# A change to a kernel

A Trainium2 kernel in raw Bass. Each change is traced through the code before it is run; then its result is given, and at the end why.

## The inputs

From the reference program:

~~~python
kernel_name = 'mk_decoder_postln_d1_seqx_r8_4365b9'
~~~

The reference program's inputs, by name, type and shape:

~~~text
x: float32 [8, 128, 128]
ctx_1024: float32 [8, 77, 128]
L0_attn_w_qkv: float32 [128, 3072]
L0_attn_w_conv: float32 [16, 1, 13, 1]
L0_attn_w_fc: float32 [1024, 128]
L0_attn_b_fc: float32 [128]
L0_ffn_gate_w: float32 [128, 8]
L0_ffn_w1: float32 [8, 128, 512]
L0_ffn_b1: float32 [8, 512]
L0_ffn_w2: float32 [8, 512, 128]
L0_ffn_b2: float32 [8, 128]
~~~

## The kernel

This version passes the check below. Parts that the changes do not touch are left out, as marked.

~~~python
from contextlib import ExitStack
import concourse.bass as bass
from concourse import mybir
F32 = mybir.dt.float32
U32 = mybir.dt.uint32
ALU = mybir.AluOpType
ACT = mybir.ActivationFunctionType
AX_X = mybir.AxisListType.X
P = 128
B, N, D = 8, 128, 128
H, DH = 16, 64
M = 32
L = N // M
ITERS = 6
K = 13
S = 77
E, F = 8, 512
FK = F // P
PAIRS = H // 2
HG = H // 4
# ... lines 21 to 23 left out
NB = B * N // P + E - 1
EPS = 1e-5
BANK = 512
# ... lines 27 to 31 left out
GG_SCALAR = tuple(h for h in range(H) if h not in GG_VECTOR)
# ... lines 33 to 38 stand in the diff
        r -= (((r - 7) * r + 15) * r - 13) / ((3 * r - 14) * r + 15)
    return r, r - 7, 13 / r
ROOT, QB, QA = cubic_factors()
def program(nc, x, ctx_in, w_qkv, w_conv, w_fc, b_fc, gate_w, w1, b1, w2, b2, out):
    ctx = ExitStack()
    with ctx:
        def sb(name, shape, dtype=F32):
            return ctx.enter_context(nc.sbuf_tensor(name, shape, dtype))
        def sem(name):
            return ctx.enter_context(nc.semaphore(name))
        bank = [ctx.enter_context(nc.psum_tensor(f"bank{i}", [P, BANK], F32)) for i in range(8)]
        ident = sb("ident", [P, P])
        eye_a = sb("eye_a", [P, M])
# ... lines 52 to 58 stand in the diff
        NV = sb("NV", [P, H, D])
        qkl = sb("qkl", [P, PAIRS, 2, B * M])
        GG = sb("GG", [P, B, 2, H, M])
        A1 = sb("A1", [P, B, H, M])
        E3 = sb("E3", [P, B, HG, N])
        E3T = sb("E3T", [P, 2, BANK])
        YT = sb("YT", [P, 2, BANK])
        A2 = sb("A2", [P, GROUPS, M])
        A2T = sb("A2T", [P, GROUPS, M])
        V = sb("V", [P, GROUPS, 2, M])
        MM = sb("MM", [P, GROUPS, 2, M])
        GB = sb("GB", [P, GROUPS, M])
# ... lines 71 to 95 stand in the diff
        U = gg_flat[:, 4096:8192].rearrange("p (b g d) -> p b g d", b=B, g=HG)
        CT = A1[:].rearrange("p b h m -> p (b h m)").rearrange("p (b g n) -> p b g n", b=B, g=HG)
        xTr = GB[:].rearrange("p g m -> p (g m)").rearrange("p (b n) -> p b n", b=B)
        R = E3
        v_flat = V[:].rearrange("p g w m -> p (g w m)")
        gx = v_flat[0:S, 0:1024].rearrange("p (b n) -> p b n", b=B)
        w2s = E3[:].rearrange("p b g n -> p (b g n)").rearrange("p (e k d) -> p e k d", e=E, k=FK)
# ... lines 103 to 108 stand in the diff
        slot_no = E3T[:].rearrange("p s c -> p (s c)")[:, 0:NS * P]
        chosen = [A1[:].rearrange("p b h m -> p (b h m)")[:, BANK * n:BANK * n + NS * P] for n in range(2, 8)]
        chosen += [YT[:, n, 0:NS * P] for n in range(2)]
# ... lines 112 to 120 left out
        in_wfc, in_ctx, in_taps, in_bfc = sem("in_wfc"), sem("in_ctx"), sem("in_taps"), sem("in_bfc")
        in_ffn, in_b1, taps_out, in_T = sem("in_ffn"), sem("in_b1"), sem("taps_out"), sem("in_T")
# ... lines 123 to 125 left out
        ve, ac = sem("vector_step"), sem("scalar_step")
# ... lines 127 to 136 left out
        ctxT_mm, ctxT_ready, b1T_ready = sem("ctxT_mm"), sem("ctxT_ready"), sem("b1T_ready")
# ... lines 138 to 147 left out
        U_mm, U_vector, U_scalar = sem("U_mm"), sem("U_vector"), sem("U_scalar")
# ... lines 149 to 164 stand in the diff
        up_mm, h_ready, down_mm, ys_ready = sem("up_mm"), sem("h_ready"), sem("down_mm"), sem("ys_ready")
# ... lines 166 to 169 left out
        xs_dram = nc.dram_tensor("sorted_tokens", (NB * P, ROW), F32)
        toeplitz = bass.AP(padded, 0, [[1, P], [2 * P - 1, H], [1, N]])
        cols = {}
        at = 0
        for name, n in (("mx2", GROUPS), ("rs2", GROUPS), ("cs", GROUPS), ("rows", GROUPS), ("peak", 2), ("pk", 2),
# ... lines 175 to 186 stand in the diff
        steps = ITERS * CH
# ... lines 188 to 197 left out
        def _(sp):
            sp.dma_start(x_sb[:], x.rearrange("b n d -> n b d")).then_inc(in_x, 16)
            sp.dma_start(wqkv[:, 0:1024], w_qkv[:, 0:1024]).then_inc(in_wq, 16)
            sp.dma_start(wqkv[:, 1024:2048], w_qkv[:, 1024:2048]).then_inc(in_wk, 16)
            sp.dma_start(wqkv[:, 2048:3072], w_qkv[:, 2048:3072]).then_inc(in_wv, 16)
# ... lines 203 to 210 stand in the diff
            sp.dma_start(Tt[:], toeplitz).then_inc(in_T, 16)
            sp.dma_start(gw[:], gate_w).then_inc(in_gate, 16)
            sp.dma_start(w1s[:], w1.rearrange("e d f -> d e f")).then_inc(in_ffn, 16)
            sp.wait_ge(U_mm, B)
            sp.dma_start(w2s, w2.rearrange("e (k p) d -> p e k d", k=FK)).then_inc(in_ffn, 16)
            sp.wait_ge(attn_mm, 2)
            sp.dma_start(b2s, b2.rearrange("(a e) d -> a e d", a=1).broadcast_to([P, E, D])).then_inc(in_ffn, 16)
            sp.wait_ge(xs_zero, 1 + NB)
            sp.dma_start(slot_rows(xs_dram), xs).then_inc(xs_cleared, 16)
            sp.wait_ge(xs_sent, 16 * B)
            for n, (lo, hi) in enumerate(LOADS):
                sp.dma_start(xs[:, lo:hi, :], slot_rows(xs_dram)[:, lo:hi, :]).then_inc(xs_loaded[n], 16)
            sp.wait_ge(rows_sent, 16 * NB)
# ... lines 224 to 231 stand in the diff
                                    pattern=[[-1, P]], channel_multiplier=1).then_inc(ident_ready, 1)
            nc.gpsimd.memset(tapr[:], 0.0).then_inc(taps_zero, 1)
            nc.gpsimd.memset(ones[:], 1.0).then_inc(const_ready, 1)
            for e in range(E):
# ... lines 236 to 242 stand in the diff
                nc.gpsimd.memset(block_no[:, j:j + 1], float(j)).then_inc(route_const, 1)
# ... lines 244 to 251 stand in the diff
            nc.gpsimd.tensor_copy(tapr[:, first:first + K], taps[:, ::-1]).then_inc(taps_rev, 1)
            pool.wait_ge(taps_rev, 1)
            nc.gpsimd.tensor_scalar(tapr[:, P - 1:P], tapr[:, P - 1:P], 1.0, None, ALU.add).then_inc(taps_ready, 1)
            pool.wait_ge(ident_ready, 1)
            for q in range(4):
# ... lines 257 to 266 stand in the diff
                nc.gpsimd.tensor_scalar(V[:, 16 * n:16 * n + 16, 1, :], A2[:, 16 * n:16 * n + 16], stat("c"), None,
                                        ALU.mult).then_inc(W0_ready, 1)
            for b in range(B):
                pool.wait_ge(rsum3, b + 1)
                nc.gpsimd.tensor_tensor(E3[:, b], E3[:, b], stat("r3", HG * b, HG).unsqueeze(2)
                                        .broadcast_to([P, HG, N]), ALU.mult).then_inc(attn3_ready, 1)
# ... lines 273 to 290 left out
            for n in range(4):
                lo = 4 * (n % 2)
# ... lines 293 to 306 stand in the diff
                                        ).then_inc(slot_rstd, 1)
            slot_deviation(0)
            for j in range(NB):
                if j + 1 < NB:
                    slot_deviation(j + 1)
                pool.wait_ge(number_ready, B + 1 + sum(j >= lo for lo, _ in LOADS[1:]))
                pool.wait_ge(ys_ready, j + 1)
                nc.gpsimd.indirect_dma_start(out=out.rearrange("b n d -> (b n) d"),
                                             out_offset=bass.IndirectOffsetOnAxis(number_u[:, j:j + 1], 0),
# ... lines 316 to 318 left out
        def _(pe):
            mm, tr = nc.tensor.matmul, nc.tensor.transpose
# ... lines 321 to 337 left out
            def landmarks(p):
# ... lines 339 to 342 left out
                if p >= 6:
# ... lines 344 to 350 stand in the diff
                pe.wait_ge(qkl_odd, hg + 1)
# ... lines 352 to 396 left out
            def small_transposes():
                for b in range(B):
                    n = b // 4
# ... lines 400 to 407 stand in the diff
                    for q in range(4):
                        t = A2T[quad(q), g, :]
                        i = mm(bank[3 + n][quad(q), M * (g % 16):M * (g % 16) + M], t, t, start=True, stop=True)
# ... lines 411 to 562 left out
            def transposed(src, ready, n, done):
                for b in halves[n]:
                    pe.wait_ge(ready, b + 1)
                    i = tr(bank[n][:, N * (b % 4):N * (b % 4) + N], src[:, b, :], ident[:])
                i.then_inc(done, 1)
            def context_scores(n):
                pe.wait_ge(x1T_ready, n + 1)
                for b in halves[n]:
# ... lines 571 to 615 stand in the diff
                    tokens_transposed(s + 1)
                if s < NB:
                    pe.wait_ge(xsT_ready, s + 1)
                    pe.wait_ge(w1b_ready, s + 1)
                    if s >= 3:
                        pe.wait_ge(h_ready, FK * (s - 2))
                    for k in range(FK):
                        i = mm(bank[s % 3][:, P * k:P * k + P], w1b[:, s % 3, P * k:P * k + P], xsT[:, s, :],
                               start=True, stop=True)
                    i.then_inc(up_mm, 1)
                if s + NS < NB:
                    experts.append(pe.value_load(expert_u[0:1, s + NS:s + NS + 1], min_val=0, max_val=E - 1))
                if s >= 2:
                    j = s - 2
                    pe.wait_ge(h_ready, FK * (j + 1))
# ... lines 631 to 637 left out
        def _(act):
# ... lines 639 to 650 left out
            for n in range(2, 6):
                weights_transposed(n)
                if n in (4, 5):
                    i = n - 4
                    act.wait_ge(sim2_shift, i + 1)
                    nc.scalar.activation(A2[:, 16 * i:16 * i + 16], A2[:, 16 * i:16 * i + 16], ACT.Exp,
                                         scale=DH ** -0.5 / L / L).then_inc(sim2_exp, 1)
# ... lines 658 to 667 left out
            def small_transposes():
                for n in range(2):
                    act.wait_ge(ctxT_mm, n + 1)
# ... lines 671 to 676 stand in the diff
                act.wait_ge(c_ready, 1)
                nc.scalar.activation(V[:, 16 * n:16 * n + 16, 0, :],
                                     bank[3 + n][:].rearrange("p (g m) -> p g m", g=16),
                                     ACT.Copy, scale=stat("c")).then_inc(V_ready, 2)
            head_values(0, 4, 7)
            for s in range(B + 5):
# ... lines 683 to 685 left out
                if s < B:
# ... lines 687 to 689 left out
                    for g in range(HG):
                        nc.scalar.activation(E3[:, s, g, :], bank[5 + s % 2][:, N * g:N * g + N], ACT.Exp,
                                             bias=stat("nm3", HG * s + g, 1), scale=DH ** -0.5 / L,
# ... lines 693 to 725 left out
            def transposed(n, done, ready):
                act.wait_ge(done, n + 1)
                nc.scalar.copy(xTn[:, BANK * n:BANK * n + BANK], bank[n][:]).then_inc(ready, 1)
            def context_gelu(n):
                act.wait_ge(cs_mm, n + 1)
                nc.scalar.activation(gx[:, 4 * n:4 * n + 4, :], bank[2 + n][0:S, :].rearrange("p (b n) -> p b n", b=4),
                                     ACT.Gelu_apprx_tanh).then_inc(gx_ready, 1)
            nc.scalar.preload_act_table(ACT.Gelu_apprx_tanh)
            for b in U_SCALAR[0:4]:
# ... lines 735 to 750 stand in the diff
                nc.scalar.copy(xsT[:, j, :], bank[6 + j % 2][:, 0:P]).then_inc(xsT_ready, 1)
            act.wait_ge(sorted_mm, 1)
            nc.scalar.copy(xsT[:, 0:NS, :], bank[3][:, 0:NS * P].rearrange("p (j t) -> p j t", j=NS)).then_inc(xsT_ready, NS)
            for j in range(NB):
                if NS <= j + 1 < NB:
                    tokens_transposed(j + 1)
# ... lines 757 to 759 left out
                for k in range(FK):
                    nc.scalar.activation(hT[:, j % 3, P * k:P * k + P], bank[j % 3][:, P * k:P * k + P], ACT.Gelu,
                                         bias=b1T3[:, experts[j], k:k + 1]).then_inc(h_ready, 1)
        @block.vector
        def _(dve):
            v = nc.vector
            count = [0]
            def step(ins):
                ins.then_inc(ve, 1)
                count[0] += 1
            def settle():
                dve.wait_ge(ve, count[0])
# ... lines 772 to 807 left out
            step(v.tensor_reduce(stat("rows"), A2T[:], AX_X, ALU.add))
# ... lines 809 to 817 left out
            settle()
            step(v.tensor_tensor(stat("prod")[0:1, :], stat("pk", 0, 1)[0:1, :], stat("pk", 1, 1)[0:1, :], ALU.mult))
            settle()
            v.reciprocal(stat("cinv")[0:1, :], stat("prod")[0:1, :]).then_inc(cinv_ready, 1)
# ... lines 822 to 827 stand in the diff
                    step(v.tensor_reduce(stat("mx1", H * s, H), ps, AX_X, ALU.max))
                    dve.wait_ge(sim3_mm, s + 1)
                    step(v.tensor_reduce(stat("nm3", HG * s, HG),
                                         bank[5 + s % 2][:].rearrange("p (g n) -> p g n", g=HG), AX_X, ALU.max))
                    settle()
                    v.tensor_tensor(A1[:, s], ps, stat("mx1", H * s, H).unsqueeze(2).broadcast_to([P, H, M]),
                                    ALU.subtract).then_inc(sim1_shift, 1)
# ... lines 835 to 884 left out
# ... lines 885 to 984 stand in the diff
                v.tensor_copy(w1b[:, j % 3, :], w1s[:, experts[j], :]).then_inc(w1b_ready, 1)
            dve.wait_ge(in_ffn, 48)
            for j in range(3):
                first_weights(j)
            experts += [dve.value_load(expert_u[0:1, j:j + 1], min_val=0, max_val=E - 1) for j in range(NS, NB)]
            for s in range(1, NB + 3):
                for n, (lo, hi) in enumerate(LOADS):
                    if s == lo + 1:
                        dve.wait_ge(xs_loaded[n], 16)
                        v.tensor_copy(number_u[:, lo:hi], xs[:, lo:hi, D + 1]).then_inc(number_ready, 1)
# ... lines 995 to 1011 left out
                    v.tensor_scalar(ys[:, j - 1, :], yt[:, (j - 1) % 3, :], stat("mv", 2 * j - 2, 1),
                                    stat("rstd", j - 1, 1), ALU.subtract, ALU.mult).then_inc(ys_ready, 1)
# ... lines 1014 to 1019 left out
                    v.tensor_scalar(stat("sd", j, 1), stat("mv", 2 * j + 1, 1), EPS, None, ALU.add
                                    ).then_inc(slot_var, 1)
# ... lines 1022 to 1037 left out
~~~

## The check

Each version is built for the chip and then run in the instruction-level simulator with its race detector on. The run must end, and the outputs must be finite and agree with the reference within bounds. A version can fail by a data race, a semaphore race, a deadlock, NaN or inf, wrong values, a read of memory that it has not written, or a refusal by the build. The simulator fills memory that was never written with NaN and refuses most reads of bytes that still belong to an earlier tile.

## Change 1, to the kernel above

~~~diff
--- before.py
+++ after.py
@@ -33,6 +33,10 @@
 ROW = D + 2
 NS = 3
 LOADS = ((0, 2), (2, 6), (6, NB))
+HB = B // 2
+DE = D + E
+EARLY = 4
+XA_BANKS = (4, 6, 5, 7)
 def cubic_factors():
     r = 4.0
     for _ in range(60):
@@ -52,7 +56,6 @@
         ones = sb("ones", [1, P])
         x_sb = sb("x_sb", [P, B, D])
         xT = sb("xT", [P, B * N])
-        xl = sb("xl", [P, B * M])
         wqkv = sb("wqkv", [P, 3 * H * DH])
         WT = sb("WT", [P, 3, PAIRS, D])
         wfc = sb("wfc", [P, PAIRS, D])
@@ -71,25 +74,27 @@
         Tt = sb("Tt", [P, H, N])
         taps = sb("taps", [H, K])
         tapr = sb("tapr", [H, 2 * P - 1])
-        ctxn = sb("ctxn", [S, B, D])
+        ctxe = sb("ctxe", [S, B, DE])
+        res = sb("res", [P, 2 * DE])
         ctxT = sb("ctxT", [P, B, S])
-        bfc = sb("bfc", [P, D])
         xb = sb("xb", [P, B, D])
         gw = sb("gw", [P, E])
         w1s = sb("w1s", [P, E, F])
-        b1n = sb("b1n", [E * FK, P])
         b1T = sb("b1T", [P, E * FK])
-        st = sb("st", [P, 1408])
+        st = sb("st", [P, 1440])
         prio = sb("prio", [P, E])
         before = sb("before", [P, P])
         ones_pp = sb("ones_pp", [P, P])
         counting = sb("counting", [P, P])
         full_at = sb("full_at", [P, 8])
-        upto = sb("upto", [P, E, E])
+        below = sb("below", [P, E, E])
         block_no = sb("block_no", [1, NB])
         slot_u = sb("slot_u", [P, B], U32)
         expert_u = sb("expert_u", [1, NB], U32)
         number_u = sb("number_u", [P, NB], U32)
+        xl = E3T[:, 1, 0:B * M]
+        b1n = YT[0:E * FK, 0, 0:P]
+        bfc = YT[:, 1, 0:D]
         gg_flat = GG[:].rearrange("p b w h m -> p (b w h m)")
         b1T3 = b1T[:].rearrange("p (e k) -> p e k", e=E)
         CC = gg_flat[:, 0:4096].rearrange("p (b h m) -> p b h m", b=B, h=H)
@@ -103,6 +108,8 @@
         y = wqkv[:, 0:1024].rearrange("p (b d) -> p b d", b=B)
         x1 = wqkv[:, 1024:2048].rearrange("p (b d) -> p b d", b=B)
         xTn = wqkv[:, 2048:3072]
+        ctxn = ctxe[:, :, 0:D]
+        gwc = res[:, D:DE]
         x2e = MM[:].rearrange("p g w m -> p (g w m)")[:, 0:B * ROW].rearrange("p (b c) -> p b c", b=B)
         x2 = x2e[:, :, 0:D]
         b2s = A1[:].rearrange("p b h m -> p (b h m)")[:, 0:E * D].rearrange("p (e d) -> p e d", e=E)
@@ -149,16 +156,16 @@
         attn_mm, var_ready, std_ready, x1_ready = sem("attn_mm"), sem("var_ready"), sem("std_ready"), sem("x1_ready")
         x1T_mm, x1T_ready, cs_mm, gx_ready, xa_mm = (sem("x1T_mm"), sem("x1T_ready"), sem("cs_mm"), sem("gx_ready"),
                                                      sem("xa_mm"))
-        x2_ready, x2T_mm, x2T_ready = sem("x2_ready"), sem("x2T_mm"), sem("x2T_ready")
-        gate_mm, gate_shift, gate_exp, weight_ready = (sem("gate_mm"), sem("gate_shift"), sem("gate_exp"),
-                                                       sem("weight_ready"))
+        x2_ready, res_ready, gsum_ready, gwc_ready = sem("x2_ready"), sem("res_ready"), sem("gsum_ready"), sem("gwc_ready")
+        ctxg_mm, ctxe_ready, nmr_ready = sem("ctxg_mm"), sem("ctxe_ready"), sem("nmr_ready")
+        gate_scaled, gate_exp, weight_ready = sem("gate_scaled"), sem("gate_exp"), sem("weight_ready")
         counting_ready, slot_no_ready, chosen_ready, sorted_mm = (sem("counting_ready"), sem("slot_no_ready"),
                                                                   sem("chosen_ready"), sem("sorted_mm"))
         in_gate, pos_ready, number_ready = sem("in_gate"), sem("pos_ready"), sem("number_ready")
         minus_half, pads_zero = sem("minus_half"), sem("pads_zero")
         route_const, sel_ready, nsel_ready, rank_mm = (sem("route_const"), sem("sel_ready"), sem("nsel_ready"),
                                                        sem("rank_mm"))
-        slot_ready, expert_ready = sem("slot_ready"), sem("expert_ready")
+        slot_ready, expert_ready, carry_ready = sem("slot_ready"), sem("expert_ready"), sem("carry_ready")
         xs_zero, xs_cleared, xs_sent = sem("xs_zero"), sem("xs_cleared"), sem("xs_sent")
         xs_loaded = [sem(f"xs_loaded{n}") for n in range(3)]
         xsT_mm, xsT_ready = sem("xsT_mm"), sem("xsT_ready")
@@ -175,12 +182,15 @@
                         ("prod", 1), ("cinv", 1), ("c", 1), ("mx1", B * H), ("rs1", B * H), ("nm3", B * HG),
                         ("s3", B * HG), ("r3", B * HG), ("bn", 6 * NB), ("mv", 2 * NB), ("sd", NB), ("rstd", NB),
                         ("mhalf", 1), ("pos", 1),
-                        ("gmx", B), ("grs", B), ("gp", B * E), ("gpm", B), ("gsm", B),
-                        ("gm", (1 + B) * E), ("pre1", (2 + B) * E),
-                        ("pre2", (4 + B) * E), ("pre4", (1 + B) * E), ("cmp", E * 8), ("nb", E), ("cum", E), ("start", E),
-                        ("slots", B * E), ("slot", B), ("bcmp", NB * E), ("bexp", NB)):
+                        ("gmx", B), ("grs", B), ("gp", B * E), ("gs", B * E), ("nmr", B), ("gsm", B),
+                        ("gm0", (2 + HB) * E), ("gm1", (2 + HB) * E), ("pre0", (2 + HB) * E), ("pre1", (2 + HB) * E),
+                        ("exc0", (1 + HB) * E), ("exc1", (1 + HB) * E), ("cmp", E * 8), ("tri", E * E),
+                        ("nb0", E), ("nb", E), ("start", E), ("base", E), ("cum", 2 * E), ("room", E), ("move", E),
+                        ("carry", (1 + HB) * E), ("over", HB * E),
+                        ("slots", HB * E), ("slot", B), ("bexp", NB)):
             cols[name] = (at, n)
             at += n
+        assert at <= 1440
         def stat(name, lo=0, n=None):
             a, k = cols[name]
             return st[:, a + lo:a + lo + (k if n is None else n)]
@@ -203,8 +213,8 @@
             sp.dma_start(taps[:], w_conv.rearrange("h a k b -> h (a k b)")).then_inc(in_taps, 16)
             sp.dma_start(wfc[:], w_fc.rearrange("(p c) d -> c p d", c=P)).then_inc(in_wfc, 16)
             sp.dma_start(ctxn[:], ctx_in.rearrange("b s d -> s b d")).then_inc(in_ctx, 16)
-            sp.dma_start(bfc[:], b_fc.rearrange("(a d) -> a d", a=1).broadcast_to([P, D])).then_inc(in_bfc, 16)
-            sp.dma_start(b1n[:], b1.rearrange("e (k p) -> (e k) p", k=FK)).then_inc(in_b1, 16)
+            sp.dma_start(bfc, b_fc.rearrange("(a d) -> a d", a=1).broadcast_to([P, D])).then_inc(in_bfc, 16)
+            sp.dma_start(b1n, b1.rearrange("e (k p) -> (e k) p", k=FK)).then_inc(in_b1, 16)
             sp.wait_ge(taps_ready, 1)
             sp.dma_start(padded.ap(), tapr[:]).then_inc(taps_out, 16)
             sp.wait_ge(taps_out, 16)
@@ -224,8 +234,11 @@
         @block.gpsimd
         def _(pool):
             nc.gpsimd.memset(stat("mhalf"), -0.5).then_inc(minus_half, 1)
-            for pad in (stat("gm", 0, E), stat("pre1", 0, 2 * E), stat("pre2", 0, 4 * E), stat("pre4", 0, E)):
-                nc.gpsimd.memset(pad, 0.0).then_inc(pads_zero, 1)
+            nc.gpsimd.memset(stat("carry", HB * E, E), 0.0).then_inc(pads_zero, 1)
+            for n in range(2):
+                for pad in (stat(f"gm{n}", 0, E), stat(f"gm{n}", (1 + HB) * E, E), stat(f"pre{n}", 0, 2 * E),
+                            stat(f"exc{n}", 0, E)):
+                    nc.gpsimd.memset(pad, 0.0).then_inc(pads_zero, 1)
             nc.gpsimd.memset(ident[:], 0.0).then_inc(zero_done, 1)
             pool.wait_ge(zero_done, 1)
             nc.gpsimd.affine_select(out=ident[:], in_=ident[:], compare_op=ALU.not_equal, fill=1.0, base=0,
@@ -236,7 +249,7 @@
                 nc.gpsimd.memset(prio[:, e:e + 1], float(E - e)).then_inc(const_ready, 1)
             nc.gpsimd.memset(before[:], 1.0).then_inc(route_const, 1)
             nc.gpsimd.memset(ones_pp[:], 1.0).then_inc(route_const, 1)
-            nc.gpsimd.memset(upto[:], 0.0).then_inc(route_const, 1)
+            nc.gpsimd.memset(below[:], 0.0).then_inc(route_const, 1)
             for k in range(8):
                 nc.gpsimd.memset(full_at[:, k:k + 1], float(P * k)).then_inc(route_const, 1)
             for j in range(NB):
@@ -244,8 +257,8 @@
             pool.wait_ge(route_const, 3 + 8 + NB)
             nc.gpsimd.affine_select(out=before[:], in_=before[:], compare_op=ALU.is_gt, fill=0.0, base=0,
                                     pattern=[[1, P]], channel_multiplier=-1).then_inc(route_const, 1)
-            for e in range(E):
-                nc.gpsimd.memset(upto[:, e, 0:e + 1], 1.0).then_inc(route_const, 1)
+            for e in range(1, E):
+                nc.gpsimd.memset(below[:, e, 0:e], 1.0).then_inc(route_const, 1)
             pool.wait_ge(taps_zero, 1)
             pool.wait_ge(in_taps, 16)
             first = P - 1 - K // 2
@@ -257,10 +270,12 @@
                 eye = ident[quad(q), quad(q)]
                 nc.gpsimd.tensor_scalar(eye_a[quad(q), :], eye, QA, None, ALU.mult).then_inc(const_ready, 1)
             pool.wait_ge(const_ready, 1 + E + 4)
+            nc.gpsimd.tensor_copy(res[:, 0:D], ident[:]).then_inc(res_ready, 1)
+            nc.gpsimd.memset(res[:, DE:2 * DE], 0.0).then_inc(res_ready, 1)
             pool.wait_ge(xT_ready, 2)
             nc.gpsimd.tensor_copy(xTr, xT[:].rearrange("p (b n) -> p b n", b=B)[:, :, ::-1]).then_inc(xTr_ready, 1)
             pool.wait_ge(in_bfc, 16)
-            nc.gpsimd.tensor_tensor(xb[:], x_sb[:], bfc[:].unsqueeze(1).broadcast_to([P, B, D]), ALU.add
+            nc.gpsimd.tensor_tensor(xb[:], x_sb[:], bfc.unsqueeze(1).broadcast_to([P, B, D]), ALU.add
                                     ).then_inc(xb_ready, 1)
             pool.wait_ge(c_ready, 1)
             for n in range(2):
@@ -293,14 +308,16 @@
                 pool.wait_ge(var_ready, n + 1)
                 nc.gpsimd.tensor_tensor(stat("rstd", lo, 4), stat("sd", lo, 4), stat("mhalf").broadcast_to([P, 4]),
                                         ALU.pow).then_inc(std_ready, 1)
-            pool.wait_ge(x2_ready, B)
             pool.wait_ge(xs_cleared, 16)
             pool.wait_ge(number_ready, B)
-            pool.wait_ge(weight_ready, 1)
-            pool.wait_ge(slot_ready, 1)
-            for b in range(B):
-                nc.gpsimd.indirect_dma_start(out=xs_dram.ap(), out_offset=bass.IndirectOffsetOnAxis(slot_u[:, b:b + 1], 0),
-                                             in_=x2e[:, b, :], in_offset=None).then_inc(xs_sent, 16)
+            for n in range(2):
+                pool.wait_ge(x2_ready, HB * (n + 1))
+                pool.wait_ge(weight_ready, n + 1)
+                pool.wait_ge(slot_ready, n + 1)
+                for b in range(HB * n, HB * n + HB):
+                    nc.gpsimd.indirect_dma_start(out=xs_dram.ap(),
+                                                 out_offset=bass.IndirectOffsetOnAxis(slot_u[:, b:b + 1], 0),
+                                                 in_=x2e[:, b, :], in_offset=None).then_inc(xs_sent, 16)
             def slot_deviation(j):
                 pool.wait_ge(slot_var, j + 1)
                 nc.gpsimd.tensor_tensor(stat("rstd", j, 1), stat("sd", j, 1), stat("mhalf"), ALU.pow
@@ -344,7 +361,7 @@
                     pe.wait_ge(qkl_even if p % 2 == 0 else qkl_odd, 1)
                 for w in range(2):
                     i = mm(bank[QKL_BANKS[p]][:, 256 * w:256 * w + 256], wqkv[:, 1024 * w + P * p:1024 * w + P * p + P],
-                           xl[:], start=True, stop=True)
+                           xl, start=True, stop=True)
                 i.then_inc(qkl_mm, 1)
             def sim2(hg):
                 pe.wait_ge(qkl_even, hg + 1)
@@ -400,8 +417,10 @@
                     i = tr(bank[7 * n][:, S * (b % 4):S * (b % 4) + S], ctxn[:, b, :], ident[0:S, 0:S])
                     if b == 3:
                         i.then_inc(ctxT_mm, 1)
-                tr(bank[7][:, 4 * S:4 * S + E * FK], b1n[:], ident[0:E * FK, 0:E * FK])
-                pe.wait_ge(route_const, 3 + 8 + NB + 1 + E)
+                tr(bank[7][:, 4 * S:4 * S + E * FK], b1n, ident[0:E * FK, 0:E * FK])
+                pe.wait_ge(route_const, 3 + 8 + NB + E)
+                pe.wait_ge(in_gate, 16)
+                mm(bank[7][:, BANK - P - E:BANK - P], ones_pp[:], gw[:], start=True, stop=True)
                 mm(bank[7][:, BANK - P:BANK], ones_pp[:], before[:], start=True, stop=True).then_inc(ctxT_mm, 1)
             def squares(n):
                 for g in range(16 * n, 16 * n + 16):
@@ -571,45 +590,68 @@
                     i = mm(bank[2 + n][0:S, N * (b % 4):N * (b % 4) + N], ctxT[:, b, :], xTn[:, N * b:N * b + N],
                            start=True, stop=True)
                 i.then_inc(cs_mm, 1)
+            def context_gates():
+                pe.wait_ge(ctxT_ready, 2)
+                pe.wait_ge(gwc_ready, 1)
+                for b in range(B):
+                    i = mm(bank[7][0:S, E * b:E * b + E], ctxT[:, b, :], gwc, start=True, stop=True)
+                i.then_inc(ctxg_mm, 1)
+            def residual(n):
+                pe.wait_ge(res_ready, 2)
+                if n == 1:
+                    pe.wait_ge(ctxe_ready, 1)
+                for b in halves[n]:
+                    at, w = DE * (b % 2), DE * (2 - b % 2)
+                    mm(bank[XA_BANKS[b // 2]][:, at:at + w], xTn[:, N * b:N * b + N], res[:, 0:w],
+                       start=(b % 2 == 0), stop=False)
             def context_values(n):
                 pe.wait_ge(gx_ready, n + 1)
+                pe.wait_ge(ctxe_ready, 1)
                 for b in halves[n]:
-                    i = mm(bank[4 + n][:, D * (b % 4):D * (b % 4) + D], gx[:, b, :], ctxn[:, b, :],
-                           start=True, stop=True)
-                i.then_inc(xa_mm, 1)
+                    at = DE * (b % 2)
+                    i = mm(bank[XA_BANKS[b // 2]][:, at:at + DE], gx[:, b, :], ctxe[:, b, :],
+                           start=False, stop=(b % 2 == 1))
+                    if b % 2 == 1:
+                        i.then_inc(xa_mm, 1)
+            def ranks(n):
+                out = bank[n][:, 0:(1 + HB) * E]
+                if n == 1:
+                    pe.wait_ge(carry_ready, 1)
+                    mm(out, ones_pp[:], stat("exc0", HB * E, E).unsqueeze(1).broadcast_to([P, 1 + HB, E]),
+                       start=True, stop=False)
+                    mm(out, ones[:], stat("carry")[0:1, :], start=False, stop=False)
+                pe.wait_ge(sel_ready, n + 1)
+                mm(out, before[:], stat(f"gm{n}", E, (1 + HB) * E), start=(n == 0), stop=False)
+                pe.wait_ge(nsel_ready, n + 1)
+                mm(out, ones_pp[:], stat(f"exc{n}"), start=False, stop=True).then_inc(rank_mm, 1)
+            def sorted_rows(n):
+                for b in halves[n]:
+                    pe.wait_ge(x2_ready, b + 1)
+                    pe.wait_ge(chosen_ready, b + 1)
+                    i = mm(bank[3][:, 0:NS * P], x2[:, b, :], chosen[b], start=(b == 0), stop=(b == B - 1))
+                if n == 1:
+                    i.then_inc(sorted_mm, 1)
             transposed(x1, x1_ready, 0, x1T_mm)
             attention_output(6)
             attention_output(7)
             context_scores(0)
+            context_gates()
+            residual(0)
             transposed(x1, x1_ready, 1, x1T_mm)
             context_values(0)
             context_scores(1)
+            residual(1)
+            ranks(0)
             context_values(1)
-            pe.wait_ge(in_gate, 16)
-            for n in range(2):
-                transposed(x2, x2_ready, n, x2T_mm)
-                pe.wait_ge(x2T_ready, n + 1)
-                for b in halves[n]:
-                    i = mm(bank[2][:, E * b:E * b + E], xTn[:, N * b:N * b + N], gw[:], start=True, stop=True)
-            i.then_inc(gate_mm, 1)
-            pe.wait_ge(route_const, 3 + 8 + NB + 1 + E)
-            pe.wait_ge(sel_ready, 1)
-            mm(bank[3][:, 0:B * E], before[:], stat("gm", E, B * E), start=True, stop=False)
-            pe.wait_ge(nsel_ready, 1)
-            mm(bank[3][:, 0:B * E], ones_pp[:], stat("pre4", 0, B * E), start=False, stop=True)
-            mm(bank[2][:, B * E:B * E + E], ones_pp[:], stat("pre4", B * E, E), start=True, stop=True
-               ).then_inc(rank_mm, 1)
+            ranks(1)
+            sorted_rows(0)
+            sorted_rows(1)
             def tokens_transposed(j):
                 pe.wait_ge(xs_loaded[sum(j >= lo for lo, _ in LOADS[1:])], 16)
                 if j >= NS + 2:
                     pe.wait_ge(xsT_ready, j - 1)
                 tr(bank[6 + j % 2][:, 0:P], xs[:, j, 0:D], ident[:]).then_inc(xsT_mm, 1)
-            pe.wait_ge(slot_ready, 1)
-            for b in range(B):
-                pe.wait_ge(chosen_ready, b + 1)
-                i = mm(bank[3][:, 0:NS * P], x2[:, b, :], chosen[b], start=(b == 0), stop=(b == B - 1))
-            i.then_inc(sorted_mm, 1)
-            pe.wait_ge(expert_ready, 1)
+            pe.wait_ge(expert_ready, 2)
             experts = [pe.value_load(expert_u[0:1, j:j + 1], min_val=0, max_val=E - 1) for j in range(NS)]
             for s in range(NB + 2):
                 if NS <= s + 1 < NB:
@@ -671,6 +713,7 @@
                     nc.scalar.copy(ctxT[:, 4 * n:4 * n + 4, :],
                                    bank[7 * n][:, 0:4 * S].rearrange("p (a s) -> p a s", a=4)).then_inc(ctxT_ready, 1)
                 nc.scalar.copy(counting[:], bank[7][:, BANK - P:BANK]).then_inc(counting_ready, 1)
+                nc.scalar.mul(gwc, bank[7][:, BANK - P - E:BANK - P], -1.0 / D).then_inc(gsum_ready, 1)
                 nc.scalar.copy(b1T[:], bank[7][:, 4 * S:4 * S + E * FK]).then_inc(b1T_ready, 1)
             def first_P(n):
                 act.wait_ge(P0_mm, n + 1)
@@ -735,16 +778,30 @@
                 values(b)
             for b in U_SCALAR[4:6]:
                 values(b)
+            def second_norm(n):
+                act.wait_ge(nmr_ready, n + 1)
+                act.wait_ge(std_ready, 3 + n)
+                for b in range(HB * n, HB * n + HB):
+                    nc.scalar.activation(x2[:, b, :], bank[XA_BANKS[b // 2]][:, DE * (b % 2):DE * (b % 2) + D],
+                                         ACT.Identity, bias=stat("nmr", b, 1), scale=stat("rstd", b, 1)
+                                         ).then_inc(x2_ready, 1)
+            def gate_weights(n):
+                act.wait_ge(gate_scaled, n + 1)
+                gs = stat("gs", HB * E * n, HB * E)
+                nc.scalar.activation(gs, gs, ACT.Exp).then_inc(gate_exp, 1)
             transposed(0, x1T_mm, x1T_ready)
             context_gelu(0)
+            act.wait_ge(ctxg_mm, 1)
+            nc.scalar.copy(ctxe[:, :, D:DE], bank[7][0:S, 0:B * E].rearrange("p (b e) -> p b e", b=B)
+                           ).then_inc(ctxe_ready, 1)
             transposed(1, x1T_mm, x1T_ready)
             context_gelu(1)
-            transposed(0, x2T_mm, x2T_ready)
-            transposed(1, x2T_mm, x2T_ready)
-            act.wait_ge(gate_shift, 1)
-            nc.scalar.activation(stat("gp"), stat("gp"), ACT.Exp).then_inc(gate_exp, 1)
+            second_norm(0)
+            gate_weights(0)
+            second_norm(1)
+            gate_weights(1)
             nc.scalar.preload_act_table(ACT.Gelu)
-            act.wait_ge(expert_ready, 1)
+            act.wait_ge(expert_ready, 2)
             experts = [act.value_load(expert_u[0:1, j:j + 1], min_val=0, max_val=E - 1) for j in range(NB)]
             def tokens_transposed(j):
                 act.wait_ge(xsT_mm, j - NS + 1)
@@ -822,6 +879,10 @@
             dve.wait_ge(c_mm, 1)
             v.tensor_copy(stat("c"), bank[6][:, 256:257]).then_inc(c_ready, 1)
             for s in range(B + 3):
+                if s == 1:
+                    dve.wait_ge(gsum_ready, 1)
+                    dve.wait_ge(in_gate, 16)
+                    v.tensor_tensor(gwc, gwc, gw[:], ALU.add).then_inc(gwc_ready, 1)
                 if s < B:
                     ps = bank[1 + s % 2][:].rearrange("p (h m) -> p h m", h=H)
                     dve.wait_ge(sim1_mm, s + 1)
@@ -885,100 +946,174 @@
             for b in U_VECTOR:
                 dve.wait_ge(U_mm, b + 1)
                 v.tensor_copy(U[:, b], bank[b % 4][:].rearrange("p (g d) -> p g d", g=HG)).then_inc(U_vector, 1)
-            def layer_norm(n, src, dst, ready):
-                lo, hi = 4 * (n % 2), 4 * (n % 2) + 4
-                settle()
-                for b in range(lo, hi):
-                    step(v.bn_stats(stat("bn", 6 * b, 6), src[:, b, :]))
-                settle()
-                for b in range(lo, hi):
+            def variance(n, rows):
+                lo = HB * (n % 2)
+                for b in range(lo, lo + HB):
+                    step(v.bn_stats(stat("bn", 6 * b, 6), rows(b)))
+                settle()
+                for b in range(lo, lo + HB):
                     step(v.bn_aggr(stat("mv", 2 * b, 2), stat("bn", 6 * b, 6)))
                 settle()
-                v.tensor_scalar(stat("sd", lo, 4), stat("mv", 2 * lo, 8).rearrange("p (b w) -> p b w", w=2)[:, :, 1],
-                                EPS, None, ALU.add).then_inc(var_ready, 1)
+                v.tensor_scalar(stat("sd", lo, HB), mean_var(lo)[:, :, 1], EPS, None, ALU.add).then_inc(var_ready, 1)
+            def mean_var(lo):
+                return stat("mv", 2 * lo, 2 * HB).rearrange("p (b w) -> p b w", w=2)
+            def first_norm(n):
+                lo = HB * n
+                dve.wait_ge(attn_mm, n + 1)
+                step(v.tensor_tensor(y[:, lo:lo + HB, :], xb[:, lo:lo + HB, :],
+                                     bank[4 + n][:].rearrange("p (b d) -> p b d", b=HB), ALU.add))
+                settle()
+                variance(n, lambda b: y[:, b, :])
                 dve.wait_ge(std_ready, n + 1)
-                for b in range(lo, hi):
-                    v.tensor_scalar(dst[:, b, :], src[:, b, :], stat("mv", 2 * b, 1), stat("rstd", b, 1),
-                                    ALU.subtract, ALU.mult).then_inc(ready, 1)
-            def add_and_norm(base, mm_done, dst, ready, first):
-                for n in range(2):
-                    dve.wait_ge(mm_done, n + 1)
-                    step(v.tensor_tensor(y[:, 4 * n:4 * n + 4, :], base[:, 4 * n:4 * n + 4, :],
-                                         bank[4 + n][:].rearrange("p (b d) -> p b d", b=4), ALU.add))
-                    layer_norm(first + n, y, dst, ready)
+                for b in range(lo, lo + HB):
+                    v.tensor_scalar(x1[:, b, :], y[:, b, :], stat("mv", 2 * b, 1), stat("rstd", b, 1),
+                                    ALU.subtract, ALU.mult).then_inc(x1_ready, 1)
+            he = [P, HB, E]
+            def half(name, n, k=1):
+                return stat(name, HB * k * n, HB * k)
+            def grid(a):
+                return a.rearrange("p (b e) -> p b e", e=E)
+            def xa_pair(i):
+                return bank[XA_BANKS[i]][:, 0:2 * DE].rearrange("p (b c) -> p b c", b=2)
+            def select(n):
+                for i in range(2 * n, 2 * n + 2):
+                    dve.wait_ge(xa_mm, i + 1)
+                    step(v.tensor_reduce(stat("gmx", 2 * i, 2), xa_pair(i)[:, :, D:DE], AX_X, ALU.max))
+                settle()
+                for i in range(2 * n, 2 * n + 2):
+                    step(v.tensor_tensor(grid(stat("gp", 2 * E * i, 2 * E)), xa_pair(i)[:, :, D:DE],
+                                         stat("gmx", 2 * i, 2).unsqueeze(2).broadcast_to([P, 2, E]), ALU.subtract))
+                gm = stat(f"gm{n}", E, HB * E)
+                settle()
+                step(v.scalar_tensor_tensor(out=grid(gm), in0=grid(half("gp", n, E)), scalar=0.0,
+                                            in1=prio[:].unsqueeze(1).broadcast_to(he), op0=ALU.is_ge, op1=ALU.mult))
+                settle()
+                step(v.tensor_reduce(half("gsm", n), grid(gm), AX_X, ALU.max))
+                settle()
+                v.tensor_tensor(grid(gm), grid(gm), half("gsm", n).unsqueeze(2).broadcast_to(he), ALU.is_equal
+                                ).then_inc(sel_ready, 1)
+                dve.wait_ge(sel_ready, n + 1)
+                step(v.tensor_tensor(stat(f"pre{n}", 2 * E, HB * E), stat(f"gm{n}", E, HB * E),
+                                     stat(f"gm{n}", 0, HB * E), ALU.add))
+                settle()
+                v.tensor_tensor(stat(f"exc{n}", E, HB * E), stat(f"pre{n}", 2 * E, HB * E), stat(f"pre{n}", 0, HB * E),
+                                ALU.add).then_inc(nsel_ready, 1)
+            def second_variance(n):
+                variance(2 + n, lambda b: xa_pair(b // 2)[:, b % 2, 0:D])
+            def shift_and_scale(n):
+                dve.wait_ge(std_ready, 3 + n)
+                v.scalar_tensor_tensor(out=half("nmr", n), in0=mean_var(HB * n)[:, :, 0], scalar=-1.0,
+                                       in1=half("rstd", n), op0=ALU.mult, op1=ALU.mult).then_inc(nmr_ready, 1)
+                v.tensor_tensor(grid(half("gs", n, E)), grid(half("gp", n, E)),
+                                half("rstd", n).unsqueeze(2).broadcast_to(he), ALU.mult).then_inc(gate_scaled, 1)
+            def token_weights(n):
+                dve.wait_ge(gate_exp, n + 1)
+                step(v.tensor_reduce(half("grs", n), grid(half("gs", n, E)), AX_X, ALU.add))
+                settle()
+                v.reciprocal(x2e[:, HB * n:HB * n + HB, D], half("grs", n)).then_inc(weight_ready, 1)
+            ee = [P, E, E]
+            cmp3 = grid(stat("cmp"))
+            tri = grid(stat("tri"))
+            def blocks_needed(n, out):
+                step(v.tensor_tensor(cmp3, bank[n][:, HB * E:HB * E + E].unsqueeze(2).broadcast_to(ee),
+                                     full_at[:].unsqueeze(1).broadcast_to(ee), ALU.is_gt))
+                settle()
+                step(v.tensor_reduce(stat(out), cmp3, AX_X, ALU.add))
+                settle()
+                step(v.tensor_tensor(tri, below[:], stat(out).unsqueeze(1).broadcast_to(ee), ALU.mult))
+                settle()
+            def slots_of(n):
+                slots = grid(stat("slots"))
+                settle()
+                step(v.tensor_tensor(slots, slots, grid(stat(f"gm{n}", E, HB * E)), ALU.mult))
+                settle()
+                step(v.tensor_reduce(half("slot", n), slots, AX_X, ALU.add))
+                settle()
+                v.tensor_copy(slot_u[:, HB * n:HB * n + HB], half("slot", n)).then_inc(slot_ready, 1)
+            def first_slots():
+                dve.wait_ge(rank_mm, 1)
+                blocks_needed(0, "nb0")
+                step(v.tensor_reduce(stat("start"), tri, AX_X, ALU.add))
+                settle()
+                step(v.scalar_tensor_tensor(out=grid(stat("slots")), in0=stat("start").unsqueeze(1).broadcast_to(he),
+                                            scalar=float(P), in1=grid(bank[0][:, 0:HB * E]),
+                                            op0=ALU.mult, op1=ALU.add))
+                slots_of(0)
+                v.tensor_scalar(grid(stat("carry", 0, HB * E))[0:1], stat("start")[0:1, :].unsqueeze(1).broadcast_to([1, HB, E]),
+                                float(P), None, ALU.mult).then_inc(carry_ready, 1)
+                step(v.tensor_tensor(stat("cum", 0, E), stat("start"), stat("nb0"), ALU.add))
+                settle()
+                step(v.tensor_scalar(stat("room"), stat("cum", 0, E), -1.0, stat("cum", E - 1, 1), ALU.mult, ALU.add))
+                settle()
+                step(v.tensor_tensor(stat("base"), stat("room"), stat("start"), ALU.subtract))
+            def second_slots():
+                dve.wait_ge(rank_mm, 2)
+                rank = grid(bank[1][:, 0:HB * E])
+                over = grid(stat("over"))
+                step(v.tensor_scalar(over, rank, 1.0 / P, None, ALU.mult))
+                settle()
+                step(v.tensor_tensor(over, over, stat("cum", 0, E).unsqueeze(1).broadcast_to(he), ALU.is_ge))
+                blocks_needed(1, "nb")
+                step(v.tensor_reduce(stat("move"), tri, AX_X, ALU.add))
+                settle()
+                step(v.tensor_tensor(stat("start"), stat("move"), stat("base"), ALU.add))
+                settle()
+                step(v.tensor_tensor(over, over, stat("start").unsqueeze(1).broadcast_to(he), ALU.mult))
+                settle()
+                step(v.scalar_tensor_tensor(out=grid(stat("slots")), in0=over, scalar=float(P), in1=rank,
+                                            op0=ALU.mult, op1=ALU.add))
+                slots_of(1)
+            def first_experts():
+                held = stat("mx1", 0, EARLY * E)[0:1, :].rearrange("p (j e) -> p j e", j=EARLY)
+                settle()
+                step(v.tensor_tensor(held, stat("cum", 0, E)[0:1, :].unsqueeze(1).broadcast_to([1, EARLY, E]),
+                                     block_no[:, 0:EARLY].unsqueeze(2).broadcast_to([1, EARLY, E]), ALU.is_le))
+                settle()
+                step(v.tensor_reduce(stat("bexp", 0, EARLY)[0:1, :], held, AX_X, ALU.add))
+                settle()
+                v.tensor_scalar(expert_u[:, 0:EARLY], stat("bexp", 0, EARLY)[0:1, :], float(E - 1), None, ALU.min
+                                ).then_inc(expert_ready, 1)
+            def other_experts():
+                n = NB - EARLY
+                held = stat("mx1", 0, n * 2 * E)[0:1, :].rearrange("p (j e) -> p j e", j=n)
+                first, second = stat("cum", 0, E)[0:1, :], stat("cum", E, E)[0:1, :]
+                bexp = stat("bexp", EARLY, n)[0:1, :]
+                step(v.tensor_tensor(second, stat("move")[0:1, :], stat("nb")[0:1, :], ALU.add))
+                settle()
+                step(v.tensor_tensor(second, second, stat("room")[0:1, :], ALU.add))
+                settle()
+                step(v.tensor_tensor(held, stat("cum")[0:1, :].unsqueeze(1).broadcast_to([1, n, 2 * E]),
+                                     block_no[:, EARLY:].unsqueeze(2).broadcast_to([1, n, 2 * E]), ALU.is_le))
+                settle()
+                step(v.tensor_reduce(bexp, held, AX_X, ALU.add))
+                settle()
+                step(v.scalar_tensor_tensor(out=bexp, in0=held[:, :, E - 1], scalar=-float(E), in1=bexp,
+                                            op0=ALU.mult, op1=ALU.add))
+                settle()
+                v.tensor_scalar(expert_u[:, EARLY:], bexp, float(E - 1), None, ALU.min).then_inc(expert_ready, 1)
+            def choose(n):
+                for b in range(HB * n, HB * n + HB):
+                    v.tensor_scalar(chosen[b], slot_no, stat("slot", b, 1), None, ALU.is_equal).then_inc(chosen_ready, 1)
             dve.wait_ge(xb_ready, 1)
-            add_and_norm(xb, attn_mm, x1, x1_ready, 0)
-            dve.wait_ge(x1_ready, B)
-            add_and_norm(x1, xa_mm, x2, x2_ready, 2)
-            be = [P, B, E]
-            gl = bank[2][:, 0:B * E].rearrange("p (b e) -> p b e", b=B)
-            gp = stat("gp").rearrange("p (b e) -> p b e", b=B)
-            gm = stat("gm", E, B * E).rearrange("p (b e) -> p b e", b=B)
-            dve.wait_ge(gate_mm, 1)
-            step(v.tensor_reduce(stat("gmx"), gl, AX_X, ALU.max))
-            settle()
-            v.tensor_tensor(gp, gl, stat("gmx").unsqueeze(2).broadcast_to(be), ALU.subtract).then_inc(gate_shift, 1)
-            dve.wait_ge(gate_exp, 1)
-            step(v.tensor_reduce(stat("grs"), gp, AX_X, ALU.add))
-            settle()
-            step(v.reciprocal(stat("grs"), stat("grs")))
-            settle()
-            step(v.tensor_tensor(gp, gp, stat("grs").unsqueeze(2).broadcast_to(be), ALU.mult))
-            settle()
-            step(v.tensor_reduce(stat("gpm"), gp, AX_X, ALU.max))
-            settle()
-            step(v.tensor_tensor(gm, gp, stat("gpm").unsqueeze(2).broadcast_to(be), ALU.is_equal))
-            settle()
-            step(v.tensor_tensor(gm, gm, prio[:].unsqueeze(1).broadcast_to(be), ALU.mult))
-            settle()
-            step(v.tensor_reduce(stat("gsm"), gm, AX_X, ALU.max))
-            settle()
-            v.tensor_tensor(gm, gm, stat("gsm").unsqueeze(2).broadcast_to(be), ALU.is_equal).then_inc(sel_ready, 1)
-            dve.wait_ge(pads_zero, 4)
-            dve.wait_ge(sel_ready, 1)
-            step(v.tensor_tensor(stat("pre1", 2 * E, B * E), stat("gm", E, B * E), stat("gm", 0, B * E), ALU.add))
-            settle()
-            step(v.tensor_tensor(stat("pre2", 4 * E, B * E), stat("pre1", 2 * E, B * E), stat("pre1", 0, B * E),
-                                 ALU.add))
-            settle()
-            v.tensor_tensor(stat("pre4", E, B * E), stat("pre2", 4 * E, B * E), stat("pre2", 0, B * E), ALU.add
-                            ).then_inc(nsel_ready, 1)
-            v.tensor_copy(x2e[:, :, D], stat("gpm")).then_inc(weight_ready, 1)
-            dve.wait_ge(route_const, 3 + 8 + NB + 1 + E)
-            dve.wait_ge(rank_mm, 1)
-            ee = [P, E, E]
-            cmp3 = stat("cmp").rearrange("p (e k) -> p e k", e=E)
-            step(v.tensor_tensor(cmp3, bank[2][:, B * E:B * E + E].unsqueeze(2).broadcast_to(ee),
-                                 full_at[:].unsqueeze(1).broadcast_to(ee), ALU.is_gt))
-            settle()
-            step(v.tensor_reduce(stat("nb"), cmp3, AX_X, ALU.add))
-            settle()
-            step(v.tensor_tensor(cmp3, upto[:], stat("nb").unsqueeze(1).broadcast_to(ee), ALU.mult))
-            settle()
-            step(v.tensor_reduce(stat("cum"), cmp3, AX_X, ALU.add))
-            settle()
-            step(v.tensor_tensor(stat("start"), stat("cum"), stat("nb"), ALU.subtract))
-            settle()
-            slots = stat("slots").rearrange("p (b e) -> p b e", b=B)
-            step(v.scalar_tensor_tensor(out=slots, in0=stat("start").unsqueeze(1).broadcast_to(be), scalar=float(P),
-                                        in1=bank[3][:, 0:B * E].rearrange("p (b e) -> p b e", b=B),
-                                        op0=ALU.mult, op1=ALU.add))
-            settle()
-            step(v.tensor_tensor(slots, slots, gm, ALU.mult))
-            settle()
-            step(v.tensor_reduce(stat("slot"), slots, AX_X, ALU.add))
-            settle()
-            v.tensor_copy(slot_u[:], stat("slot")).then_inc(slot_ready, 1)
-            bcmp = stat("bcmp")[0:1, :].rearrange("p (j e) -> p j e", j=NB)
-            step(v.tensor_tensor(bcmp, stat("cum")[0:1, :].unsqueeze(1).broadcast_to([1, NB, E]),
-                                 block_no[:].unsqueeze(2).broadcast_to([1, NB, E]), ALU.is_le))
-            settle()
-            step(v.tensor_reduce(stat("bexp")[0:1, :], bcmp, AX_X, ALU.add))
-            settle()
-            v.tensor_scalar(expert_u[:], stat("bexp")[0:1, :], float(E - 1), None, ALU.min).then_inc(expert_ready, 1)
+            first_norm(0)
+            first_norm(1)
+            dve.wait_ge(pads_zero, 9)
+            dve.wait_ge(route_const, 3 + 8 + NB + E)
             dve.wait_ge(slot_no_ready, NS)
-            for b in range(B):
-                v.tensor_scalar(chosen[b], slot_no, stat("slot", b, 1), None, ALU.is_equal).then_inc(chosen_ready, 1)
+            select(0)
+            second_variance(0)
+            first_slots()
+            shift_and_scale(0)
+            select(1)
+            token_weights(0)
+            second_variance(1)
+            second_slots()
+            shift_and_scale(1)
+            choose(0)
+            choose(1)
+            token_weights(1)
+            first_experts()
+            other_experts()
             dve.wait_ge(expert_ready, 1)
             experts = [dve.value_load(expert_u[0:1, j:j + 1], min_val=0, max_val=E - 1) for j in range(NS)]
             def first_weights(j):
~~~

### Trace

1. Hunks in order.
- Constants `HB=4`, `DE=136`, `EARLY=4`, `XA_BANKS=(4,6,5,7)`.
- Tensors `xl`, `ctxn`, `bfc` and `b1n` become `ctxe`, `res` and views of `E3T[:,1]`, `YT[0:32,0]`, `YT[:,1]`; `st` grows to 1440; `upto` becomes `below`.
- Semaphores: `x2T_*`, `gate_mm`, `gate_shift` go; `res_ready`, `gsum_ready`, `gwc_ready`, `ctxg_mm`, `ctxe_ready`, `nmr_ready`, `gate_scaled`, `carry_ready` come.
- Stat columns are renamed.
- SP: the `bfc` and `b1n` DMAs go to the views.
- Pool: nine pads, `below`, `res` fill, and the scatter in two halves.
- PE: gate column sums in bank 7, `context_gates`, `residual`, accumulating `context_values`, `ranks` in banks 0 and 1, `sorted_rows`; `expert_ready` waited at 2.
- ACT: `gwc` scaling, `ctxe` copy, `second_norm`, `gate_weights`; `expert_ready` at 2.
- DVE: `gwc` add in the loop, then normalisation and routing in halves; `expert_u` is written in two instructions.

2. Stat space: does the column list fit? `assert at <= 1440` guards it at build. In the printed part, `gm0` is 6*8=48 columns and `gs` 64. The front of the list is left out, so the total cannot be formed here.

3. Pads. `carry` tail is one memset, then two trips of four: 9 increments. `dve.wait_ge(pads_zero, 9)` matches. `below` rows e=1..7 give 7 increments, so `route_const` totals 3+8+NB+1+7 = 3+8+NB+E, which both new waits ask for.

4. Bank 7 in `small_transposes`: context uses columns 0..307, `b1n` 308..339, gate sums 376..383, counting 384..511. No overlap. Each `start=True` clears written-bits of the bank, not data, as the Trainium skill states for PSUM, and no later matmul here accumulates. ACT reads after `ctxT_mm` reaches 2, carried by the last matmul.

5. `gwc`: ACT writes `-sum/D` and increments `gsum_ready`; DVE waits for it and `in_gate`, adds `gw`, increments `gwc_ready`. PE waits `gwc_ready` before `context_gates` and then `residual`. Every reader is covered; `res[:,0:D]` and the zero tail are covered by `res_ready` 2.

6. Accumulation pairs. For b=0, `w=272`, `start=True` writes both halves of bank 4 (x1 and gate columns, zeros in the second half); b=1 adds at 136..271 with `start=False`. Then `context_values(0)` adds with `start=False`. b=2,3 use bank 6; b=4,5 bank 5; b=6,7 bank 7. 272 columns fit in 512. One `start` per bank, so no group clears another's bits. `residual(1)` overwrites bank 7 only after `ctxe_ready`, so the gate columns have been copied. Bank 4 and bank 5 attention values are read before `x1_ready`, which leads through `x1T_ready`. Earlier readers of banks 6 and 7 are on omitted lines.

7. Could the new order deadlock? DVE `select(0)` wants `xa_mm` 2. PE reaches `context_values(0)` after `transposed(x1,...,1)`, which needs only `first_norm(1)`; ACT has supplied gelu(0) and `ctxe`. `ranks(0)` wants `sel_ready` and `nsel_ready` 1, both from `select(0)`. `first_slots` follows with `rank_mm` 1; PE goes on to `context_values(1)`; `select(1)` then feeds `ranks(1)`, whose `carry_ready` came from `first_slots`. `sorted_rows` follows `choose`, after `rank_mm` 2. ACT `second_norm(0)` wants `nmr_ready` 1, and Pool's third `std_ready` comes from `second_variance(0)`. The chain runs forward.

8. Rank arithmetic. `pre[b]=gm[b]+gm[b-1]`, `exc[1+b]=pre[b]+pre[b-2]`, so `exc[4]` is the half total and `exc[0]=0`. `ranks(1)` adds the first total to all five groups, and `carry` adds start*128 only to the first four. Its last group is the grand total, as `blocks_needed(1,"nb")` requires. `over` compares rank/128 with `cum`; overflowed rows move by `(move+base)*128`, where `base=total-cum-start`. Consistent.

9. DVE statistics: are the same-engine reads settled? `slots_of` begins with `settle()`; `cum` and `base` are behind later settles before `second_slots` uses them; `select` waits on `sel_ready` before building `pre`. The Trainium skill says that program order and the DRAIN do not make a same-engine read-after-write safe on VectorE, so each of these waits matters. `choose` follows settled `slot` values.

10. `expert_u`. `first_experts` writes columns 0..3 with `.then_inc(expert_ready, 1)`; `other_experts` writes `expert_u[:, EARLY:]`, also `.then_inc(expert_ready, 1)`. Total 2. PE and ACT wait for 2, and so read all columns safely. On DVE the retained line is `dve.wait_ge(expert_ready, 1)`. Does that cover its loads? The first list reads j=0..2, inside the first four columns: covered.

11. The second DVE list is `experts += [dve.value_load(expert_u[0:1, j:j + 1], ...) for j in range(NS, NB)]`. j=3 is covered; j=4 to NB-1 are written by the last instruction of `other_experts`. Before this change the single increment made 1 mean every column. Now 1 is met by `first_experts`.

12. Does something between close it? After `other_experts` the printed lines run: wait `expert_ready` 1, three loads, `first_weights` (a copy that increments `w1b_ready`), `dve.wait_ge(in_ffn, 48)`, three copies, then the loads. `in_ffn` counts SP DMAs, whose gates are `U_mm` and `attn_mm`, long before. There is no `settle()` and the final write does not go through `step`. The last settle precedes the `tensor_scalar`. `value_load` runs on the sequencer, while the write is an engine instruction; dispatch is not completion, and the skill gives no order there. So the write of `expert_u[:,4:]` and the reads from j=4 are unordered.

13. Remaining places. The Pool scatter by halves waits `x2_ready` 4(n+1), `weight_ready`, `slot_ready`: closed. ACT's in-place exp on `gs` waits `gate_scaled`. The reuse of `YT` and `E3T` by `bfc`, `b1n` and `xl` depends on omitted writers and cannot be settled.

14. Weighing: the one firm fault is the stale threshold of 1 in front of DVE's loads of j>=4, present on every schedule as a missing order, whatever values are read. The race detector should report it on `expert_u`. The reservation is whether the simulator counts a load on the writer's own engine as ordered; the former wait there suggests that it is not. The forecast is a data race.

Verdict before the run: it fails with a data race (chance of passing: 24 in 100).

### Result

The version failed with a data race.

~~~text
RaceCondition: Single-core race (core 0)
READ(expert_u) without proper synchronization with prior op WRITE(expert_u) which is DVE instruction #293, but this READ is only synchronized with DVE instructions through #292.
Prior Instruction I-4069 : DVE TensorScalarPtr wait:S[vector_step]>=138 out=[dt.uint32@expert_u_set+4:[[15, 1], [1, 11]]] in=[dt.float32@st_set+1379:[[1440, 1], [1, 11]], 7] op0=AluOpType.min reverse0=False op1=AluOpType.bypass reverse1=False apply_transpose=False is_tensor_scalar_addr=False is_scalar_tensor_tensor=False is_tensor_tensor_scan=False negate_second_output=False  update:S[expert_ready]++1
Current Instruction I-4130 : DVE TensorLoad out=[R[DVE_tmp_load_expert_u_4129]] in=[dt.uint32@expert_u_set+4:[[15, 1], [1, 1]]] 
~~~

## Trying a fix

Step 12 found this. Instruction #293, `update:S[expert_ready]++1`, is the last write in `other_experts`, 11 columns from +4; I-4130 is the j=4 load, ordered only through #292. DVE's threshold must be 2, as on PE and ACT; no printed wait repeats the slip.

~~~diff
--- before.py
+++ after.py
@@ -1115,5 +1115,5 @@
             first_experts()
             other_experts()
-            dve.wait_ge(expert_ready, 1)
+            dve.wait_ge(expert_ready, 2)
             experts = [dve.value_load(expert_u[0:1, j:j + 1], min_val=0, max_val=E - 1) for j in range(NS)]
             def first_weights(j):
~~~

Both increments of `expert_ready` come from DVE instructions issued before this wait, so a count of 2 is reached without help from code behind it: no deadlock is added. It orders both writes of `expert_u` before all fifteen DVE loads, and no space or other count changes. The remaining risk is a fault that the race hid in the expert loop, whose bank and buffer reuse stands partly in left-out lines, or in the final values. A pass is likely. Chance of passing: 84 in 100.

The patched version passed the check.

The pass, in the simulator and not on a chip, bears out that a threshold of 2 orders both writes of `expert_u` before every DVE load. The patch cures the fault rather than quieting the check. It orders slightly more than the readers need: the loads of j=0 to 2 need a count of no more than 1, and now wait for the second write too. Keeping 1 there and adding a wait for 2 before `experts += [dve.value_load(` would spare that.

## Why change 1 failed

The rule comes from the message: a `value_load` needs a wait or an explicit drain that covers the DVE instruction that wrote the word, even on the same engine. In the kernel before the change one increment covered all the columns, so 1 sufficed.

Chip: unclear, not run. The Trainium skill's VectorE page measures stale same-engine reads without a semaphore, but says one intervening operation removes them; the readers measured there are Vector and ScalarE operations, and this reader is a register load after queued copies.

The trace in hindsight. Steps 10 to 12 decided it, and they hold. Step 12's claim that `value_load` runs on the sequencer is an inference; the message only calls it a DVE TensorLoad. The result settles step 14's reservation: the checker does not count a load on the writer's own engine as ordered.

Step 2 is wrong that the front of the column list is left out: the list is printed whole, and only the definition of `GROUPS` is missing. The message puts column 4 of `bexp`, the last entry, at 1379, so its 15 columns start at 1375 and the total is 1390, within 1440.

Steps 6 and 13 left doubts on omitted lines (earlier readers of banks 6 and 7, reuse of `YT` and `E3T`). The patched version keeps those parts and passes, in the simulator only.

To carry over. When one write that signals a semaphore is split into parts that each signal it, recheck the threshold of every wait on it against the part its readers touch, including register loads on the writing engine.
